# A change to a kernel

A Trainium2 kernel in Tile for eight cores. Each change is traced through the code before it is run; then its result is given, and at the end why.

## The inputs

From the reference program:

~~~python
kernel_name = 'mk_conv_preact_d1_conv_nchw128_15c5c1'
_drawn_inputs = setup_float32
def setup_float32(seed: int = 0):
    np.random.seed(seed)
    _w = jnp.asarray
    def _rec_inputs():
        import jax
        import jax.numpy as jnp
        _gk = jax.random.key(0)
        x = -9.26e-05 + 0.9999 * jax.random.normal(jax.random.fold_in(_gk, 1), (128, 128, 48, 48), jnp.float32)
        return x
    x = _rec_inputs()
    def _L0_conv_setup():
        import jax, jax.numpy as jnp
        import numpy as np
        B, H, W = (128, 48, 48)
        CEN_IN, CEN_OUT, DIR_IN, DIR_OUT, CEN_K, DIR_K = (32, 32, 24, 24, 3, 5)
        C_IN = CEN_IN + 4 * DIR_IN
        def _dwconv(x, k):
            C = x.shape[1]
            return jax.lax.conv_general_dilated(x, k[:, None], window_strides=(1, 1), padding='SAME', dimension_numbers=('NCHW', 'OIHW', 'NCHW'), feature_group_count=C)
        key = jax.random.key(0)
        ks = jax.random.split(key, 8)
        s = 0.1
        return {'x': jax.random.normal(ks[0], (B, C_IN, H, W), dtype=jnp.float32), 'cen_tensor': jax.random.normal(ks[1], (CEN_IN, CEN_K, CEN_K), dtype=jnp.float32) * s, 'dir_tensor': jax.random.normal(ks[2], (DIR_IN, DIR_K), dtype=jnp.float32) * s, 'cen2cen': jax.random.normal(ks[3], (CEN_OUT, CEN_IN), dtype=jnp.float32) * s, 'par2cen': jax.random.normal(ks[4], (CEN_OUT, DIR_IN), dtype=jnp.float32) * s, 'dia2cen': jax.random.normal(ks[5], (CEN_OUT, DIR_IN), dtype=jnp.float32) * s, 'cen2dir': jax.random.normal(ks[6], (DIR_OUT, CEN_IN), dtype=jnp.float32) * s, 'dir2dir': jax.random.normal(ks[7], (DIR_OUT, DIR_IN), dtype=jnp.float32) * s}
    _L0_conv_all = _L0_conv_setup()
    _L0_conv_in = {k: v for k, v in _L0_conv_all.items() if k in ('cen_tensor', 'dir_tensor', 'cen2cen', 'par2cen', 'dia2cen', 'cen2dir', 'dir2dir', )}
    del _L0_conv_all
    return {
        "x": x,
        "L0_conv_cen_tensor": _L0_conv_in["cen_tensor"],
        "L0_conv_dir_tensor": _L0_conv_in["dir_tensor"],
        "L0_conv_cen2cen": _L0_conv_in["cen2cen"],
        "L0_conv_par2cen": _L0_conv_in["par2cen"],
        "L0_conv_dia2cen": _L0_conv_in["dia2cen"],
        "L0_conv_cen2dir": _L0_conv_in["cen2dir"],
        "L0_conv_dir2dir": _L0_conv_in["dir2dir"],
    }
def setup_float32(seed=0):
    import zlib
    import numpy as np
    out = dict(_drawn_inputs(seed))
    spreads = {}
    factors = {}
    for name, (base, spread) in spreads.items():
        noise = np.random.default_rng([zlib.crc32(name.encode()), seed]).standard_normal(out[name].shape)
        drawn = base * np.exp(spread * noise) if base else spread * noise
        out[name] = jnp.asarray(drawn.astype(out[name].dtype))
    for name, factor in factors.items():
        out[name] = (out[name] * factor).astype(out[name].dtype)
    return out
def setup_inputs():
    return {k: jnp.asarray(v).astype(jnp.bfloat16) for k, v in setup_float32(0).items()}
~~~

## The kernel

This version passes the check below.

~~~python
import numpy as np
from concourse import mybir
import concourse.bass as bass
from concourse.expressions import smin, smax
from concourse.libnrt import PhysicalAddress, logical_to_physical_core_id, get_dma_mask_from_physical
bf = mybir.dt.bfloat16
f32 = mybir.dt.float32
ET = mybir.EngineType
AF = mybir.ActivationFunctionType
OP = mybir.AluOpType
HW = 2304
NSLOT = 21
OWN = 3
NBUF = 4
STAG = 3
RING = 3
EXCL = {0: ()}
for _s in range(1, 20):
    EXCL[_s] = (1,) if _s % 4 == 0 else (4 + (_s - _s // 4) % 4,)
EXCL[20] = (5, 6, 7)
ACTIVE = [[c for c in range(8) if c not in EXCL[s] and (c > 0 or s < OWN)] for s in range(NSLOT)]
FIRST_IMG = [1]
for _s in range(NSLOT - 2):
    FIRST_IMG.append(FIRST_IMG[-1] + len(ACTIVE[_s]))
assert FIRST_IMG[-1] + len(ACTIVE[NSLOT - 2]) == 125 and len(ACTIVE[NSLOT - 1]) == 4
def input_shard_spec():
    return {}
def taps():
    c = [(dy, dx) for dy in (-1, 0, 1) for dx in (-1, 0, 1)]
    c.sort(key=lambda t: t != (0, 0))
    lst = [(0, (t[0] + 1) * 3 + t[1] + 1, t[0], t[1]) for t in c]
    dirs = {2: lambda k: (0, k - 2), 3: lambda k: (k - 2, 0), 4: lambda k: (k - 2, k - 2), 1: lambda k: (k - 2, 2 - k)}
    for seg in (2, 3, 4, 1):
        for k in (0, 1, 3, 4, 2):
            lst.append((seg, k) + dirs[seg](k))
    return lst
TAPS = taps()
NT = len(TAPS)
PER = 2 * NT
SEG_C0 = (0, 96, 32, 56, 80)
def image_of(s, core):
    if s == NSLOT - 1:
        return {1: 0, 2: 125, 3: 126, 4: 127}[core]
    return FIRST_IMG[s] + ACTIVE[s].index(core)
def entries(s):
    return [c for c in ACTIVE[s] if c > 0]
def local(ch):
    return ch if ch < 32 else ch - 96 if ch >= 104 else (ch - 32) % 24
def seg_of(ch):
    return 0 if ch < 32 else (2, 3, 4, 1)[(ch - 32) // 24]
def kernel(tc, ins, outs):
    nc = tc.nc
    x = ins["x"]
    out = outs[0]
    ov = out.rearrange("b c h w -> b c (h w)")
    W = {k.replace("L0_conv_", ""): v for k, v in ins.items()}
    pid = nc.sync.partition_id()
    e = np.zeros((32, 8, 128), np.float32)
    for k in range(32):
        e[k, 0, k] = 1
    for j in range(4):
        for k in range(24):
            e[k, 1, 32 + 24 * j + k] = 1
            e[k, 2 + j, 32 + 24 * j + k] = 1
    for q in range(4):
        for k in range(32):
            e[k, 6, 32 * q + k] = 1
            if k < 24:
                e[k, 7, 32 * q + 8 + k] = 1
    consts = nc.inline_tensor(e.astype(mybir.dt.np(bf)))
    fc = np.zeros((128, 128 + 10 + 5), np.float32)
    for ch in range(128):
        for m in range(128):
            if local(ch) // 4 == (m % 32) // 4:
                fc[ch, m] = 0.25
        fc[ch, 128 + 2 * seg_of(ch): 130 + 2 * seg_of(ch)] = 1.0
    for p in range(128):
        l = p % 32
        for s in range(5):
            pad = (s == 1 and l < 8) or (s >= 2 and l >= 24)
            fc[p, 138 + s] = 1.0 if pad else 1e-5
    fcd = nc.inline_tensor(fc)
    with tc.sbuf_pool(name="one", bufs=1) as one, tc.sbuf_pool(name="op", bufs=5) as opool, \
            tc.sbuf_pool(name="sm", bufs=3) as sm, tc.sbuf_pool(name="rv", bufs=1) as rvp, \
            tc.psum_pool(name="cv", bufs=7) as cvp, tc.psum_pool(name="sp", bufs=1) as spp:
        cst = one.tile([32, 8, 128], bf, name="cst")
        fct = one.tile([128, 143], f32, name="fct")
        z = one.tile([32, 7, 4, 32], bf, name="z")
        zt = one.tile([32, 14], bf, name="zt")
        tapv = one.tile([128, 19], f32, name="tapv")
        at = [one.tile([128, 128], bf, name=f"at{s}") for s in range(5)]
        wt = [one.tile([128, 128], bf, name=f"wt{t}") for t in range(NT)]
        raws = [one.tile([128, 5, 16, 48], bf, name=f"raw{k}") for k in range(NBUF)]
        ress = [one.tile([128, HW], bf, name=f"res{k}") for k in range(NBUF)]
        dummy = one.tile([128, 1], f32, name="dummy")
        def image_ap(i):
            if i == NSLOT - 1:
                idx = smin(smin(smax(1000 * pid - 1000, 0), pid + 123), 127)
            else:
                idx = pid + (FIRST_IMG[i] - (0 if i < OWN else 1))
                for sk in EXCL[i]:
                    idx = idx - smin(smax(pid - sk, 0), 1)
            return x[bass.ds(idx, 1)]
        def load(i):
            raw, res = raws[i % NBUF], ress[i % NBUF]
            b = image_ap(i)
            cond = None if i < OWN else (pid > 0)
            if i == 0:
                for h in range(2):
                    src = bass.AP(b.tensor, b.offset + 1152 * h, [[HW, 128], [1, 1152]])
                    nc.sync.dma_start(out=res[:, 1152 * h:1152 * h + 1152], in_=src)
            else:
                nc.sync.dma_start(out=res[:], in_=b.rearrange("b c h w -> (b c) (h w)"), cond=cond)
            if i < NSLOT - 1:
                for s in (0, 2, 3, 4, 1):
                    src = bass.AP(b.tensor, b.offset + (SEG_C0[s] * HW - 96), [[576, 4], [HW, 32], [1, 768]])
                    dst = raw[:, s].rearrange("p a b -> p (a b)")
                    nc.sync.dma_start(out=dst, in_=src, cond=cond)
                return
            for s0, ns, c0, cs in ((0, 2, 0, 96), (2, 3, 32, 24)):
                for q in range(4):
                    r0, r1 = max(12 * q - 2, 0), min(12 * q + 14, 48)
                    l0 = r0 - (12 * q - 2)
                    n = (r1 - r0) * 48
                    src = bass.AP(b.tensor, b.offset + (c0 * HW + r0 * 48), [[HW, 32], [cs * HW, ns], [1, n]])
                    dst = raw[32 * q:32 * q + 32, s0:s0 + ns, l0:l0 + r1 - r0, :].rearrange("p s a b -> p s (a b)")
                    nc.sync.dma_start(out=dst, in_=src, cond=cond)
        bns = {}
        def bn(i, k):
            if k == 0:
                bns[i] = sm.tile([128, 6, 6], f32, name="bn")
            nc.vector.bn_stats(out=bns[i][:, k], in_=ress[i % NBUF][:, 384 * k:384 * k + 384])
        def aggr(i):
            mv = sm.tile([128, 2], f32, name="mv")
            st = sm.tile([128, 5, 2], f32, name="st")
            nc.vector.bn_aggr(out=mv[:], in_=bns.pop(i)[:].rearrange("p a b -> p (a b)"))
            nc.vector.scalar_tensor_tensor(out=mv[:, 1:2], in0=mv[:, 0:1], scalar=mv[:, 0:1], in1=mv[:, 1:2], op0=OP.mult, op1=OP.add)
            nc.vector.tensor_tensor(out=st[:], in0=fct[:, 128:138].rearrange("p (a b) -> p a b", b=2),
                                    in1=mv[:].unsqueeze(1).broadcast_to([128, 5, 2]), op=OP.mult)
            return st
        def stats_mm(st):
            sp = spp.tile([128, 5, 2], f32, name="sp")
            nc.tensor.matmul(sp[:].rearrange("p a b -> p (a b)"), fct[:, 0:128], st[:].rearrange("p a b -> p (a b)"), start=True, stop=True)
            return sp
        def post1(sp):
            m2 = sm.tile([128, 5], f32, name="m2")
            sd = sm.tile([128, 5], f32, name="sd")
            mean = sm.tile([128, 5], f32, name="mean")
            nc.vector.tensor_copy(out=mean[:], in_=sp[:, :, 0])
            nc.vector.scalar_tensor_tensor(out=m2[:], in0=mean[:], scalar=-1.0, in1=mean[:], op0=OP.mult, op1=OP.mult)
            nc.vector.tensor_tensor(out=m2[:], in0=sp[:, :, 1], in1=m2[:], op=OP.add)
            nc.vector.scalar_tensor_tensor(out=m2[:], in0=m2[:], scalar=0.0, in1=fct[:, 138:143], op0=OP.max, op1=OP.add)
            nc.scalar.sqrt(out=sd[:], in_=m2[:])
            return mean, sd
        def post2(i, mean, sd, order):
            raw = raws[i % NBUF]
            rs = sm.tile([128, 5], f32, name="rs")
            nbias = sm.tile([128, 5], f32, name="nbias")
            nc.vector.reciprocal(out=rs[:], in_=sd[:])
            nc.vector.scalar_tensor_tensor(out=nbias[:], in0=mean[:], scalar=-1.0, in1=rs[:], op0=OP.mult, op1=OP.mult)
            for s, eng in order:
                v = raw[:, s].rearrange("p a b -> p (a b)")
                if eng == "v":
                    nc.vector.tensor_scalar(out=v, in0=v, scalar1=rs[:, s:s + 1], scalar2=nbias[:, s:s + 1], op0=OP.mult, op1=OP.add)
                else:
                    nc.scalar.activation(out=v, in_=v, func=AF.Identity, scale=rs[:, s:s + 1], bias=nbias[:, s:s + 1])
        def setup_dma():
            nc.vector.memset(z[:], 0.0)
            nc.vector.memset(zt[:], 0.0)
            nc.vector.memset(dummy[:], 1.0)
            nc.scalar.dma_start(out=zt[:, 0:9], in_=W["cen_tensor"].rearrange("c a b -> c (a b)"))
            nc.scalar.dma_start(out=zt[0:24, 9:14], in_=W["dir_tensor"][:])
            nc.gpsimd.dma_start(out=cst[:], in_=consts[:])
            for k, nm in enumerate(("cen2cen", "cen2dir", "par2cen", "dir2dir", "dia2cen")):
                o, n = W[nm].shape
                wb = W[nm][:]
                eng = nc.scalar if k < 2 else nc.gpsimd
                eng.dma_start(out=z[0:o, k, :, 0:n], in_=bass.AP(wb.tensor, wb.offset, [[n, o], [0, 4], [1, n]]))
            nc.gpsimd.dma_start(out=fct[:], in_=fcd[:])
            nc.scalar.sqrt(out=dummy[:], in_=dummy[:])
            nc.gpsimd.tensor_copy(out=z[:, 5, :, 8:32], in_=z[:, 3, :, 0:24])
            nc.gpsimd.tensor_copy(out=z[:, 6, :, 8:32], in_=z[:, 4, :, 0:24])
        def setup_w1():
            rep = lambda m: z[:, m].rearrange("p a b -> p (a b)")
            tp = spp.tile([128, 19], f32, name="sp")
            nc.tensor.matmul(tp[:, 0:14], cst[:, 6], zt[:], start=True, stop=True)
            nc.tensor.matmul(tp[:, 14:19], cst[:, 7], zt[:, 9:14], start=True, stop=True)
            nc.scalar.copy(out=tapv[:], in_=tp[:])
            comp = {0: ((0, 0), (1, 1)), 2: ((2, 0), (3, 2)), 3: ((2, 0), (3, 3)), 4: ((4, 0), (3, 4)), 1: ((6, 0), (5, 5))}
            for s in (0, 2, 3, 4, 1):
                ps = cvp.tile([128, 512], f32, name="cv")
                for n, (m, ei) in enumerate(comp[s]):
                    nc.tensor.matmul(ps[:, 0:128], rep(m), cst[:, ei], start=(n == 0), stop=(n == 1))
                nc.scalar.copy(out=at[s][:], in_=ps[:, 0:128])
                if s == 0:
                    tap_weights("a", range(0, 5))
        def tap_weights(eng, ts):
            for t in ts:
                s, k, dy, dx = TAPS[t]
                col = k if s == 0 else (14 + k if s == 1 else 9 + k)
                sc = tapv[:, col:col + 1]
                if eng == "a":
                    nc.scalar.activation(out=wt[t][:], in_=at[s][:], func=AF.Copy, scale=sc)
                else:
                    e = nc.vector if eng == "v" else nc.gpsimd
                    e.tensor_scalar(out=wt[t][:], in0=at[s][:], scalar1=sc, scalar2=None, op0=OP.mult)
        ps_of, o_of = {}, {}
        def step(q, g):
            i, r = divmod(g, PER)
            ch, t = divmod(r, NT)
            raw, res = raws[i % NBUF], ress[i % NBUF]
            if t == 0:
                ps_of[q] = cvp.tile([128, 512], f32, name="cv")
            ps = ps_of[q]
            s, k, dy, dx = TAPS[t]
            ra, rb = 12 * q + 6 * ch, 12 * q + 6 * ch + 6
            a = max(ra, -dy, 0) - ra
            b = min(rb, 48 - dy) - ra
            ca, cb = max(0, -dx), min(48, 48 - dx)
            pv = ps[:, 0:288].rearrange("p (a b) -> p a b", b=48)[:, a:b, ca:cb]
            l = 6 * ch + 2
            rv = raw[32 * q:32 * q + 32, s, l + a + dy:l + b + dy, ca + dx:cb + dx]
            nc.tensor.matmul(pv, wt[t][32 * q:32 * q + 32, :], rv, start=(t == 0), stop=(t == NT - 1))
            if t == NT - 1:
                sl = slice(ra * 48, rb * 48)
                if i == 0:
                    if (i, ch) not in o_of:
                        o_of[(i, ch)] = opool.tile([128, 4, 288], bf, name=f"oh{ch}", bufs=1)
                    ot = o_of[(i, ch)][:, q]
                else:
                    if i not in o_of:
                        o_of[i] = opool.tile([128, HW], bf, name="o")
                    ot = o_of[i][:, sl]
                nc.vector.tensor_tensor(out=ot, in0=ps[:, 0:288], in1=res[:, sl], op=OP.add)
        recv = rvp.tile([128, RING, 7, HW], bf, name="recv")
        def route(arm, core):
            d = logical_to_physical_core_id(arm.logical - arm.logical % 8 + core, 0)
            return dict(pid=PhysicalAddress.from_phys(d, 0).pnc, routing_id=arm.pa.rid,
                        dma_engine_mask=get_dma_mask_from_physical(arm.pa.phys, d))
        def runs(cores):
            out_runs = []
            for c in cores:
                if out_runs and out_runs[-1][-1] == c - 1:
                    out_runs[-1].append(c)
                else:
                    out_runs.append([c])
            return out_runs
        INC = lambda c: 16 if c < 4 else 8
        def exchange(cc, data, half1, credit, s, half=None):
            ents = entries(s)
            b = s % RING
            if half is not None:
                groups = [[c] for c in ents]
            elif s < OWN + 1:
                groups = [[c] for c in ents]
            else:
                groups = runs([c for c in ents if c < 4]) + runs([c for c in ents if c >= 4])
            w = slice(None) if half is None else slice(half * 1152, half * 1152 + 1152)
            for arm in tc.SwitchCoreId([ET.Pool, ET.SP], n=128):
                r = arm.logical % 8
                if r == 0:
                    hv = lambda img: ov[img].rearrange("c (q k n) -> c k q n", q=4, k=2)[:, half]
                    if half is not None:
                        for q in range(4):
                            nc.sync.dma_start(out=hv(image_of(s, 0))[:, q], in_=o_of[(0, half)][:, q])
                    elif s < OWN:
                        nc.sync.dma_start(out=ov[image_of(s, 0)], in_=o_of[s][:])
                    cc.wait_entry_barrier(synchronizes=[])
                    for g in groups:
                        n = len(g)
                        for c in g:
                            sem = (half1 if half else data[b])[c - 1]
                            cc.wait_inc(sem, INC(c), acquire=[recv[:, b, c - 1, w]])
                        img = image_of(s, g[0])
                        if [image_of(s, c) for c in g] != list(range(img, img + n)):
                            for c in g:
                                nc.sync.dma_start(out=ov[image_of(s, c)], in_=recv[:, b, c - 1])
                        elif half is not None:
                            nc.sync.dma_start(out=hv(img), in_=recv[:, b, g[0] - 1, w].rearrange("p (q n) -> p q n", q=4))
                        else:
                            nc.sync.dma_start(out=ov[img:img + n].rearrange("b c f -> c b f"), in_=recv[:, b, g[0] - 1:g[0] - 1 + n])
                    if half != 0:
                        for c in ents:
                            if any(c in ACTIVE[s2] for s2 in range(s + RING, NSLOT, RING)):
                                cc.remote_sem_update(credit[b], **route(arm, c), release=[recv[:, b, c - 1]])
                elif r in ents:
                    if any(r in ACTIVE[s2] for s2 in range(s - RING, -1, -RING)):
                        cc.wait_inc(credit[b], INC(r), block_collective=True)
                    sem = (half1 if half else data[b])[r - 1]
                    src = o_of[s][:] if half is None else o_of[(0, half)][:].rearrange("p a b -> p (a b)")
                    cc.remote_dma(recv[:, b, r - 1, w], src, remote_sem=sem, **route(arm, 0))
                else:
                    cc.wait_entry_barrier(synchronizes=[])
        STEADY = ((0, "v"), (2, "a"), (3, "a"), (4, "a"), (1, "a"))
        FIRST = ((0, "v"), (2, "a"), (3, "v"), (4, "a"), (1, "v"))
        N = NSLOT
        with tc.manual_schedule(engines={ET.PE, ET.DVE, ET.Activation, ET.Pool}), \
                tc.collective(replica_groups=[list(range(8))], shared_outs=[recv[:]], sems=8 * RING + 7,
                              alternate_barrier_sems=True) as cc:
            sems = list(cc.sems)
            data = [sems[7 * b:7 * b + 7] for b in range(RING)]
            half1 = sems[7 * RING:7 * RING + 7]
            credit = sems[7 * RING + 7:]
            send = lambda s, half=None: exchange(cc, data, half1, credit, s, half)
            setup_dma()
            load(0)
            load(1)
            load(2)
            setup_w1()
            for k in range(6):
                bn(0, k)
            st = aggr(0)
            tap_weights("p", range(19, NT))
            tap_weights("a", range(5, 9))
            tap_weights("v", range(9, 13))
            nc.gpsimd.memset(ress[3][:], 0.0)
            nc.gpsimd.memset(raws[3][:], 0.0)
            ms = post1(stats_mm(st))
            post2(0, *ms, FIRST)
            tap_weights("v", range(13, 19))
            BN_AT = (9, 12, 15, 18, 21, 24)
            for t in range(PER * N + 3 * STAG):
                i, r = divmod(t, PER)
                if i < N:
                    if r == 12 and i + 3 < N:
                        load(i + 3)
                    if i + 1 < N:
                        if r in BN_AT:
                            bn(i + 1, BN_AT.index(r))
                        if r == 27:
                            st = aggr(i + 1)
                        if r == 38:
                            ms = post1(stats_mm(st))
                        if r == 44:
                            post2(i + 1, *ms, STEADY)
                for q in range(4):
                    g = t - STAG * q
                    if 0 <= g < PER * N:
                        step(q, g)
                if t == NT + 3 * STAG:
                    send(0, 0)
                if r == 10 and i >= 1:
                    send(i - 1, 1 if i == 1 else None)
            send(N - 1)
~~~

## The check

Each version is built for the chip and then run in the instruction-level simulator with its race detector on. The run must end, and the outputs must be finite and agree with the reference within bounds. A version can fail by a data race, a semaphore race, a deadlock, NaN or inf, wrong values, a read of memory that it has not written, or a refusal by the build. The simulator fills memory that was never written with NaN and refuses most reads of bytes that still belong to an earlier tile. Tile gives a tile its slot at its first write; tiles of one tag take their slots in the order in which the code first writes them, while other ready work may be reordered; a deadlock over slots is found when the kernel is built.

## Change 1, to the kernel above

~~~diff
--- before.py
+++ after.py
@@ -12,42 +12,37 @@
 NSLOT = 21
 OWN = 3
 NBUF = 4
-STAG = 3
+LAG = 10
 RING = 3
-EXCL = {0: ()}
-for _s in range(1, 20):
-    EXCL[_s] = (1,) if _s % 4 == 0 else (4 + (_s - _s // 4) % 4,)
-EXCL[20] = (5, 6, 7)
-ACTIVE = [[c for c in range(8) if c not in EXCL[s] and (c > 0 or s < OWN)] for s in range(NSLOT)]
-FIRST_IMG = [1]
-for _s in range(NSLOT - 2):
-    FIRST_IMG.append(FIRST_IMG[-1] + len(ACTIVE[_s]))
-assert FIRST_IMG[-1] + len(ACTIVE[NSLOT - 2]) == 125 and len(ACTIVE[NSLOT - 1]) == 4
+NT = 9
+NCH = 6
+PER = NT * NCH
+def active_sets():
+    sets = []
+    for s in range(NSLOT):
+        far = [4, 5, 6, 7] if s == 0 else [4] if s == NSLOT - 1 else [c for c in (4, 5, 6, 7) if c != 4 + s % 4]
+        sets.append(([0] if s < OWN else []) + [1, 2, 3] + far)
+    return sets
+ACTIVE = active_sets()
+FIRST_IMG = [sum(len(a) for a in ACTIVE[:s]) for s in range(NSLOT + 1)]
+assert FIRST_IMG[-1] == 128
 def input_shard_spec():
     return {}
-def taps():
-    c = [(dy, dx) for dy in (-1, 0, 1) for dx in (-1, 0, 1)]
-    c.sort(key=lambda t: t != (0, 0))
-    lst = [(0, (t[0] + 1) * 3 + t[1] + 1, t[0], t[1]) for t in c]
-    dirs = {2: lambda k: (0, k - 2), 3: lambda k: (k - 2, 0), 4: lambda k: (k - 2, k - 2), 1: lambda k: (k - 2, 2 - k)}
-    for seg in (2, 3, 4, 1):
-        for k in (0, 1, 3, 4, 2):
-            lst.append((seg, k) + dirs[seg](k))
+SEG_C0 = {"h": 32, "v": 56, "d1": 80, "d2": 104}
+OFFS = {"h": lambda k: (0, k - 2), "v": lambda k: (k - 2, 0), "d1": lambda k: (k - 2, k - 2), "d2": lambda k: (k - 2, 2 - k)}
+def taps(q):
+    if q == 0:
+        lst = [(t, t // 3 - 1, t % 3 - 1) for t in range(9)]
+    else:
+        a, b = (("h", "v"), ("v", "d1"), ("d1", "d2"))[q - 1]
+        lst = [(k,) + OFFS[a](k) for k in range(5)] + [(5 + n,) + OFFS[b](k) for n, k in enumerate((0, 1, 3, 4))]
+    lst.sort(key=lambda t: (t[1], t[2]) != (0, 0))
     return lst
-TAPS = taps()
-NT = len(TAPS)
-PER = 2 * NT
-SEG_C0 = (0, 96, 32, 56, 80)
+TAPS = [taps(q) for q in range(4)]
 def image_of(s, core):
-    if s == NSLOT - 1:
-        return {1: 0, 2: 125, 3: 126, 4: 127}[core]
     return FIRST_IMG[s] + ACTIVE[s].index(core)
 def entries(s):
     return [c for c in ACTIVE[s] if c > 0]
-def local(ch):
-    return ch if ch < 32 else ch - 96 if ch >= 104 else (ch - 32) % 24
-def seg_of(ch):
-    return 0 if ch < 32 else (2, 3, 4, 1)[(ch - 32) // 24]
 def kernel(tc, ins, outs):
     nc = tc.nc
     x = ins["x"]
@@ -55,76 +50,51 @@
     ov = out.rearrange("b c h w -> b c (h w)")
     W = {k.replace("L0_conv_", ""): v for k, v in ins.items()}
     pid = nc.sync.partition_id()
-    e = np.zeros((32, 8, 128), np.float32)
+    e = np.zeros((32, 9, 128), np.float32)
     for k in range(32):
         e[k, 0, k] = 1
+        e[k, 6, k] = 1
     for j in range(4):
         for k in range(24):
-            e[k, 1, 32 + 24 * j + k] = 1
-            e[k, 2 + j, 32 + 24 * j + k] = 1
-    for q in range(4):
-        for k in range(32):
-            e[k, 6, 32 * q + k] = 1
-            if k < 24:
-                e[k, 7, 32 * q + 8 + k] = 1
+            ch = 32 + 24 * j + k
+            e[k, 1, ch] = 1
+            e[k, 2 + j, ch] = 1
+            first = j == ch // 32 - 1
+            e[k, 7 if first else 8, ch] = 1
     consts = nc.inline_tensor(e.astype(mybir.dt.np(bf)))
-    fc = np.zeros((128, 128 + 10 + 5), np.float32)
-    for ch in range(128):
-        for m in range(128):
-            if local(ch) // 4 == (m % 32) // 4:
-                fc[ch, m] = 0.25
-        fc[ch, 128 + 2 * seg_of(ch): 130 + 2 * seg_of(ch)] = 1.0
-    for p in range(128):
-        l = p % 32
-        for s in range(5):
-            pad = (s == 1 and l < 8) or (s >= 2 and l >= 24)
-            fc[p, 138 + s] = 1.0 if pad else 1e-5
+    fc = np.kron(np.eye(32), np.full((4, 4), 0.25)).astype(np.float32)
     fcd = nc.inline_tensor(fc)
     with tc.sbuf_pool(name="one", bufs=1) as one, tc.sbuf_pool(name="op", bufs=5) as opool, \
             tc.sbuf_pool(name="sm", bufs=3) as sm, tc.sbuf_pool(name="rv", bufs=1) as rvp, \
             tc.psum_pool(name="cv", bufs=7) as cvp, tc.psum_pool(name="sp", bufs=1) as spp:
-        cst = one.tile([32, 8, 128], bf, name="cst")
-        fct = one.tile([128, 143], f32, name="fct")
-        z = one.tile([32, 7, 4, 32], bf, name="z")
-        zt = one.tile([32, 14], bf, name="zt")
-        tapv = one.tile([128, 19], f32, name="tapv")
-        at = [one.tile([128, 128], bf, name=f"at{s}") for s in range(5)]
+        cst = one.tile([32, 9, 128], bf, name="cst")
+        fct = one.tile([128, 128], f32, name="fct")
+        z = one.tile([32, 6, 128], bf, name="z")
+        zt = one.tile([32, 3, 9], bf, name="zt")
+        tapv = one.tile([128, NT], f32, name="tapv")
+        eps = one.tile([128, 1], f32, name="eps")
+        dummy = one.tile([128, 1], f32, name="dummy")
+        at = one.tile([128, 128], bf, name="at")
         wt = [one.tile([128, 128], bf, name=f"wt{t}") for t in range(NT)]
-        raws = [one.tile([128, 5, 16, 48], bf, name=f"raw{k}") for k in range(NBUF)]
         ress = [one.tile([128, HW], bf, name=f"res{k}") for k in range(NBUF)]
-        dummy = one.tile([128, 1], f32, name="dummy")
+        xns = [one.tile([128, 48, 48], bf, name=f"xn{k}") for k in range(3)]
         def image_ap(i):
+            idx = pid + FIRST_IMG[i]
+            for c in range(8):
+                if c not in ACTIVE[i]:
+                    idx = idx - smin(smax(pid - c, 0), 1)
             if i == NSLOT - 1:
-                idx = smin(smin(smax(1000 * pid - 1000, 0), pid + 123), 127)
-            else:
-                idx = pid + (FIRST_IMG[i] - (0 if i < OWN else 1))
-                for sk in EXCL[i]:
-                    idx = idx - smin(smax(pid - sk, 0), 1)
+                idx = smin(idx, 127)
             return x[bass.ds(idx, 1)]
         def load(i):
-            raw, res = raws[i % NBUF], ress[i % NBUF]
+            res = ress[i % NBUF]
             b = image_ap(i)
-            cond = None if i < OWN else (pid > 0)
             if i == 0:
                 for h in range(2):
                     src = bass.AP(b.tensor, b.offset + 1152 * h, [[HW, 128], [1, 1152]])
                     nc.sync.dma_start(out=res[:, 1152 * h:1152 * h + 1152], in_=src)
             else:
-                nc.sync.dma_start(out=res[:], in_=b.rearrange("b c h w -> (b c) (h w)"), cond=cond)
-            if i < NSLOT - 1:
-                for s in (0, 2, 3, 4, 1):
-                    src = bass.AP(b.tensor, b.offset + (SEG_C0[s] * HW - 96), [[576, 4], [HW, 32], [1, 768]])
-                    dst = raw[:, s].rearrange("p a b -> p (a b)")
-                    nc.sync.dma_start(out=dst, in_=src, cond=cond)
-                return
-            for s0, ns, c0, cs in ((0, 2, 0, 96), (2, 3, 32, 24)):
-                for q in range(4):
-                    r0, r1 = max(12 * q - 2, 0), min(12 * q + 14, 48)
-                    l0 = r0 - (12 * q - 2)
-                    n = (r1 - r0) * 48
-                    src = bass.AP(b.tensor, b.offset + (c0 * HW + r0 * 48), [[HW, 32], [cs * HW, ns], [1, n]])
-                    dst = raw[32 * q:32 * q + 32, s0:s0 + ns, l0:l0 + r1 - r0, :].rearrange("p s a b -> p s (a b)")
-                    nc.sync.dma_start(out=dst, in_=src, cond=cond)
+                nc.sync.dma_start(out=res[:], in_=b.rearrange("b c h w -> (b c) (h w)"), cond=None if i < OWN else (pid > 0))
         bns = {}
         def bn(i, k):
             if k == 0:
@@ -132,106 +102,97 @@
             nc.vector.bn_stats(out=bns[i][:, k], in_=ress[i % NBUF][:, 384 * k:384 * k + 384])
         def aggr(i):
             mv = sm.tile([128, 2], f32, name="mv")
-            st = sm.tile([128, 5, 2], f32, name="st")
             nc.vector.bn_aggr(out=mv[:], in_=bns.pop(i)[:].rearrange("p a b -> p (a b)"))
             nc.vector.scalar_tensor_tensor(out=mv[:, 1:2], in0=mv[:, 0:1], scalar=mv[:, 0:1], in1=mv[:, 1:2], op0=OP.mult, op1=OP.add)
-            nc.vector.tensor_tensor(out=st[:], in0=fct[:, 128:138].rearrange("p (a b) -> p a b", b=2),
-                                    in1=mv[:].unsqueeze(1).broadcast_to([128, 5, 2]), op=OP.mult)
-            return st
-        def stats_mm(st):
-            sp = spp.tile([128, 5, 2], f32, name="sp")
-            nc.tensor.matmul(sp[:].rearrange("p a b -> p (a b)"), fct[:, 0:128], st[:].rearrange("p a b -> p (a b)"), start=True, stop=True)
+            return mv
+        def stats_mm(mv):
+            sp = spp.tile([128, 2], f32, name="sp")
+            nc.tensor.matmul(sp[:], fct[:], mv[:], start=True, stop=True)
             return sp
-        def post1(sp):
-            m2 = sm.tile([128, 5], f32, name="m2")
-            sd = sm.tile([128, 5], f32, name="sd")
-            mean = sm.tile([128, 5], f32, name="mean")
-            nc.vector.tensor_copy(out=mean[:], in_=sp[:, :, 0])
-            nc.vector.scalar_tensor_tensor(out=m2[:], in0=mean[:], scalar=-1.0, in1=mean[:], op0=OP.mult, op1=OP.mult)
-            nc.vector.tensor_tensor(out=m2[:], in0=sp[:, :, 1], in1=m2[:], op=OP.add)
-            nc.vector.scalar_tensor_tensor(out=m2[:], in0=m2[:], scalar=0.0, in1=fct[:, 138:143], op0=OP.max, op1=OP.add)
-            nc.scalar.sqrt(out=sd[:], in_=m2[:])
-            return mean, sd
-        def post2(i, mean, sd, order):
-            raw = raws[i % NBUF]
-            rs = sm.tile([128, 5], f32, name="rs")
-            nbias = sm.tile([128, 5], f32, name="nbias")
-            nc.vector.reciprocal(out=rs[:], in_=sd[:])
-            nc.vector.scalar_tensor_tensor(out=nbias[:], in0=mean[:], scalar=-1.0, in1=rs[:], op0=OP.mult, op1=OP.mult)
-            for s, eng in order:
-                v = raw[:, s].rearrange("p a b -> p (a b)")
+        def post(sp):
+            ms = sm.tile([128, 2], f32, name="ms")
+            var = sm.tile([128, 1], f32, name="var")
+            rs = sm.tile([128, 1], f32, name="rs")
+            nbias = sm.tile([128, 1], f32, name="nbias")
+            nc.vector.tensor_copy(out=ms[:], in_=sp[:])
+            nc.vector.scalar_tensor_tensor(out=var[:], in0=ms[:, 0:1], scalar=ms[:, 0:1], in1=ms[:, 1:2], op0=OP.mult, op1=OP.subtract)
+            nc.vector.tensor_scalar(out=var[:], in0=var[:], scalar1=0.0, scalar2=None, op0=OP.min)
+            nc.scalar.activation(out=var[:], in_=var[:], func=AF.Sqrt, scale=-1.0, bias=eps[:])
+            nc.vector.reciprocal(out=rs[:], in_=var[:])
+            nc.vector.scalar_tensor_tensor(out=nbias[:], in0=ms[:, 0:1], scalar=-1.0, in1=rs[:], op0=OP.mult, op1=OP.mult)
+            return rs, nbias
+        def norm(i, rs, nbias, parts):
+            for eng, r0, r1 in parts:
+                src = ress[i % NBUF][:, 48 * r0:48 * r1]
+                dst = xns[i % 3][:, r0:r1].rearrange("p a b -> p (a b)")
                 if eng == "v":
-                    nc.vector.tensor_scalar(out=v, in0=v, scalar1=rs[:, s:s + 1], scalar2=nbias[:, s:s + 1], op0=OP.mult, op1=OP.add)
-                else:
-                    nc.scalar.activation(out=v, in_=v, func=AF.Identity, scale=rs[:, s:s + 1], bias=nbias[:, s:s + 1])
+                    nc.vector.tensor_scalar(out=dst, in0=src, scalar1=rs[:], scalar2=nbias[:], op0=OP.mult, op1=OP.add)
+                else:
+                    nc.scalar.activation(out=dst, in_=src, func=AF.Identity, scale=rs[:], bias=nbias[:])
         def setup_dma():
             nc.vector.memset(z[:], 0.0)
             nc.vector.memset(zt[:], 0.0)
-            nc.vector.memset(dummy[:], 1.0)
-            nc.scalar.dma_start(out=zt[:, 0:9], in_=W["cen_tensor"].rearrange("c a b -> c (a b)"))
-            nc.scalar.dma_start(out=zt[0:24, 9:14], in_=W["dir_tensor"][:])
+            nc.vector.memset(eps[:], 1e-5)
+            nc.scalar.sqrt(out=dummy[:], in_=eps[:])
+            nc.scalar.dma_start(out=zt[:, 0], in_=W["cen_tensor"].rearrange("c a b -> c (a b)"))
+            nc.scalar.dma_start(out=zt[0:24, 1, 0:5], in_=W["dir_tensor"][:])
             nc.gpsimd.dma_start(out=cst[:], in_=consts[:])
-            for k, nm in enumerate(("cen2cen", "cen2dir", "par2cen", "dir2dir", "dia2cen")):
-                o, n = W[nm].shape
+            nc.gpsimd.dma_start(out=fct[:], in_=fcd[:])
+            nc.scalar.dma_start(out=z[:, 0, 0:32], in_=W["cen2cen"][:])
+            nc.scalar.dma_start(out=z[0:24, 1, 0:32], in_=W["cen2dir"][:])
+            for nm, c0 in (("par2cen", 32), ("dia2cen", 80)):
                 wb = W[nm][:]
-                eng = nc.scalar if k < 2 else nc.gpsimd
-                eng.dma_start(out=z[0:o, k, :, 0:n], in_=bass.AP(wb.tensor, wb.offset, [[n, o], [0, 4], [1, n]]))
-            nc.gpsimd.dma_start(out=fct[:], in_=fcd[:])
-            nc.scalar.sqrt(out=dummy[:], in_=dummy[:])
-            nc.gpsimd.tensor_copy(out=z[:, 5, :, 8:32], in_=z[:, 3, :, 0:24])
-            nc.gpsimd.tensor_copy(out=z[:, 6, :, 8:32], in_=z[:, 4, :, 0:24])
-        def setup_w1():
-            rep = lambda m: z[:, m].rearrange("p a b -> p (a b)")
-            tp = spp.tile([128, 19], f32, name="sp")
-            nc.tensor.matmul(tp[:, 0:14], cst[:, 6], zt[:], start=True, stop=True)
-            nc.tensor.matmul(tp[:, 14:19], cst[:, 7], zt[:, 9:14], start=True, stop=True)
+                nc.gpsimd.dma_start(out=z[:, 0, c0:c0 + 48].rearrange("p (a b) -> p a b", a=2),
+                                    in_=bass.AP(wb.tensor, wb.offset, [[24, 32], [0, 2], [1, 24]]))
+            nc.scalar.dma_start(out=z[0:24, 2, 32:56], in_=W["dir2dir"][:])
+            for j in range(1, 4):
+                nc.gpsimd.tensor_copy(out=z[0:24, 2 + j, 32 + 24 * j:56 + 24 * j], in_=z[0:24, 2, 32:56])
+            for d0, d1, s0 in ((5, 7, 0), (7, 9, 3), (2, 3, 2)):
+                nc.gpsimd.tensor_copy(out=zt[0:24, 2, d0:d1], in_=zt[0:24, 1, s0:s0 + d1 - d0])
+        def setup_w():
+            tp = spp.tile([128, NT], f32, name="sp")
+            for n in range(3):
+                nc.tensor.matmul(tp[:], cst[:, 6 + n], zt[:, n], start=(n == 0), stop=(n == 2))
             nc.scalar.copy(out=tapv[:], in_=tp[:])
-            comp = {0: ((0, 0), (1, 1)), 2: ((2, 0), (3, 2)), 3: ((2, 0), (3, 3)), 4: ((4, 0), (3, 4)), 1: ((6, 0), (5, 5))}
-            for s in (0, 2, 3, 4, 1):
-                ps = cvp.tile([128, 512], f32, name="cv")
-                for n, (m, ei) in enumerate(comp[s]):
-                    nc.tensor.matmul(ps[:, 0:128], rep(m), cst[:, ei], start=(n == 0), stop=(n == 1))
-                nc.scalar.copy(out=at[s][:], in_=ps[:, 0:128])
-                if s == 0:
-                    tap_weights("a", range(0, 5))
+            ps = cvp.tile([128, 512], f32, name="cv")
+            for n in range(6):
+                nc.tensor.matmul(ps[:, 0:128], z[:, n], cst[:, n], start=(n == 0), stop=(n == 5))
+            nc.scalar.copy(out=at[:], in_=ps[:, 0:128])
         def tap_weights(eng, ts):
             for t in ts:
-                s, k, dy, dx = TAPS[t]
-                col = k if s == 0 else (14 + k if s == 1 else 9 + k)
-                sc = tapv[:, col:col + 1]
+                sc = tapv[:, t:t + 1]
                 if eng == "a":
-                    nc.scalar.activation(out=wt[t][:], in_=at[s][:], func=AF.Copy, scale=sc)
+                    nc.scalar.activation(out=wt[t][:], in_=at[:], func=AF.Copy, scale=sc)
                 else:
                     e = nc.vector if eng == "v" else nc.gpsimd
-                    e.tensor_scalar(out=wt[t][:], in0=at[s][:], scalar1=sc, scalar2=None, op0=OP.mult)
+                    e.tensor_scalar(out=wt[t][:], in0=at[:], scalar1=sc, scalar2=None, op0=OP.mult)
         ps_of, o_of = {}, {}
         def step(q, g):
-            i, r = divmod(g, PER)
-            ch, t = divmod(r, NT)
-            raw, res = raws[i % NBUF], ress[i % NBUF]
-            if t == 0:
-                ps_of[q] = cvp.tile([128, 512], f32, name="cv")
-            ps = ps_of[q]
-            s, k, dy, dx = TAPS[t]
-            ra, rb = 12 * q + 6 * ch, 12 * q + 6 * ch + 6
+            gc, n = divmod(g, NT)
+            i, c = divmod(gc, NCH)
+            xn, res = xns[i % 3], ress[i % NBUF]
+            if q == 0 and n == 0:
+                ps_of[gc] = cvp.tile([128, 512], f32, name="cv")
+            ps = ps_of[gc]
+            t, dy, dx = TAPS[q][n]
+            ra, rb = 8 * c, 8 * c + 8
             a = max(ra, -dy, 0) - ra
             b = min(rb, 48 - dy) - ra
             ca, cb = max(0, -dx), min(48, 48 - dx)
-            pv = ps[:, 0:288].rearrange("p (a b) -> p a b", b=48)[:, a:b, ca:cb]
-            l = 6 * ch + 2
-            rv = raw[32 * q:32 * q + 32, s, l + a + dy:l + b + dy, ca + dx:cb + dx]
-            nc.tensor.matmul(pv, wt[t][32 * q:32 * q + 32, :], rv, start=(t == 0), stop=(t == NT - 1))
-            if t == NT - 1:
-                sl = slice(ra * 48, rb * 48)
+            pv = ps[:, 0:384].rearrange("p (a b) -> p a b", b=48)[:, a:b, ca:cb]
+            rv = xn[32 * q:32 * q + 32, ra + a + dy:ra + b + dy, ca + dx:cb + dx]
+            nc.tensor.matmul(pv, wt[t][32 * q:32 * q + 32, :], rv, start=(q == 0 and n == 0), stop=(q == 3 and n == NT - 1))
+            if q == 3 and n == NT - 1:
                 if i == 0:
-                    if (i, ch) not in o_of:
-                        o_of[(i, ch)] = opool.tile([128, 4, 288], bf, name=f"oh{ch}", bufs=1)
-                    ot = o_of[(i, ch)][:, q]
+                    h = c // 3
+                    if (0, h) not in o_of:
+                        o_of[(0, h)] = opool.tile([128, 1152], bf, name=f"oh{h}", bufs=1)
+                    ot = o_of[(0, h)][:, 384 * (c % 3):384 * (c % 3) + 384]
                 else:
                     if i not in o_of:
                         o_of[i] = opool.tile([128, HW], bf, name="o")
-                    ot = o_of[i][:, sl]
-                nc.vector.tensor_tensor(out=ot, in0=ps[:, 0:288], in1=res[:, sl], op=OP.add)
+                    ot = o_of[i][:, 384 * c:384 * c + 384]
+                nc.vector.tensor_tensor(out=ot, in0=ps[:, 0:384], in1=res[:, 384 * c:384 * c + 384], op=OP.add)
         recv = rvp.tile([128, RING, 7, HW], bf, name="recv")
         def route(arm, core):
             d = logical_to_physical_core_id(arm.logical - arm.logical % 8 + core, 0)
@@ -259,10 +220,8 @@
             for arm in tc.SwitchCoreId([ET.Pool, ET.SP], n=128):
                 r = arm.logical % 8
                 if r == 0:
-                    hv = lambda img: ov[img].rearrange("c (q k n) -> c k q n", q=4, k=2)[:, half]
                     if half is not None:
-                        for q in range(4):
-                            nc.sync.dma_start(out=hv(image_of(s, 0))[:, q], in_=o_of[(0, half)][:, q])
+                        nc.sync.dma_start(out=ov[image_of(s, 0)][:, w], in_=o_of[(0, half)][:])
                     elif s < OWN:
                         nc.sync.dma_start(out=ov[image_of(s, 0)], in_=o_of[s][:])
                     cc.wait_entry_barrier(synchronizes=[])
@@ -276,7 +235,7 @@
                             for c in g:
                                 nc.sync.dma_start(out=ov[image_of(s, c)], in_=recv[:, b, c - 1])
                         elif half is not None:
-                            nc.sync.dma_start(out=hv(img), in_=recv[:, b, g[0] - 1, w].rearrange("p (q n) -> p q n", q=4))
+                            nc.sync.dma_start(out=ov[img][:, w], in_=recv[:, b, g[0] - 1, w])
                         else:
                             nc.sync.dma_start(out=ov[img:img + n].rearrange("b c f -> c b f"), in_=recv[:, b, g[0] - 1:g[0] - 1 + n])
                     if half != 0:
@@ -287,12 +246,10 @@
                     if any(r in ACTIVE[s2] for s2 in range(s - RING, -1, -RING)):
                         cc.wait_inc(credit[b], INC(r), block_collective=True)
                     sem = (half1 if half else data[b])[r - 1]
-                    src = o_of[s][:] if half is None else o_of[(0, half)][:].rearrange("p a b -> p (a b)")
+                    src = o_of[s][:] if half is None else o_of[(0, half)][:]
                     cc.remote_dma(recv[:, b, r - 1, w], src, remote_sem=sem, **route(arm, 0))
                 else:
                     cc.wait_entry_barrier(synchronizes=[])
-        STEADY = ((0, "v"), (2, "a"), (3, "a"), (4, "a"), (1, "a"))
-        FIRST = ((0, "v"), (2, "a"), (3, "v"), (4, "a"), (1, "v"))
         N = NSLOT
         with tc.manual_schedule(engines={ET.PE, ET.DVE, ET.Activation, ET.Pool}), \
                 tc.collective(replica_groups=[list(range(8))], shared_outs=[recv[:]], sems=8 * RING + 7,
@@ -306,39 +263,36 @@
             load(0)
             load(1)
             load(2)
-            setup_w1()
+            setup_w()
             for k in range(6):
                 bn(0, k)
-            st = aggr(0)
-            tap_weights("p", range(19, NT))
-            tap_weights("a", range(5, 9))
-            tap_weights("v", range(9, 13))
+            mv = aggr(0)
+            tap_weights("a", (4, 2, 0))
+            tap_weights("p", (7, 8))
             nc.gpsimd.memset(ress[3][:], 0.0)
-            nc.gpsimd.memset(raws[3][:], 0.0)
-            ms = post1(stats_mm(st))
-            post2(0, *ms, FIRST)
-            tap_weights("v", range(13, 19))
-            BN_AT = (9, 12, 15, 18, 21, 24)
-            for t in range(PER * N + 3 * STAG):
+            tap_weights("v", (1, 3, 5, 6))
+            rs_nb = post(stats_mm(mv))
+            norm(0, *rs_nb, (("v", 0, 16), ("a", 16, 32), ("v", 32, 48)))
+            BN_AT = (4, 8, 12, 16, 20, 24)
+            for t in range(PER * N + 3 * LAG):
                 i, r = divmod(t, PER)
-                if i < N:
-                    if r == 12 and i + 3 < N:
-                        load(i + 3)
-                    if i + 1 < N:
-                        if r in BN_AT:
-                            bn(i + 1, BN_AT.index(r))
-                        if r == 27:
-                            st = aggr(i + 1)
-                        if r == 38:
-                            ms = post1(stats_mm(st))
-                        if r == 44:
-                            post2(i + 1, *ms, STEADY)
+                if r == 44 and i + 3 < N:
+                    load(i + 3)
+                if i + 1 < N:
+                    if r in BN_AT:
+                        bn(i + 1, BN_AT.index(r))
+                    if r == 26:
+                        mv = aggr(i + 1)
+                    if r == 32:
+                        rs_nb = post(stats_mm(mv))
+                    if r == 36:
+                        norm(i + 1, *rs_nb, (("a", 0, 48),))
                 for q in range(4):
-                    g = t - STAG * q
+                    g = t - LAG * q
                     if 0 <= g < PER * N:
                         step(q, g)
-                if t == NT + 3 * STAG:
+                if t == 3 * NT + 3 * LAG:
                     send(0, 0)
-                if r == 10 and i >= 1:
+                if r == 3 * LAG + 3 and i >= 1:
                     send(i - 1, 1 if i == 1 else None)
             send(N - 1)
~~~

### Trace

1. The hunks in order.
   - Constants: `LAG = 10`, `NT = 9`, `NCH = 6`, `PER = 54`. `ACTIVE` and `FIRST_IMG` are rebuilt, and taps become one list of nine per 32-channel row group.
   - Constant tables: `e` has nine planes and `fc` becomes a 128x128 group average.
   - Tiles: `raws` goes and three `xns` come in. `wt` has nine tiles, `at` is one tile, `z` and `zt` are reshaped.
   - `image_ap` and `load`: a new index; only `ress` is loaded.
   - Statistics, `post`, `norm`: one column per channel; `xns[i % 3]` is written.
   - Setup: weights are built with one `at`.
   - `step`: four row groups accumulate into one `cv` bank per 8-row chunk.
   - Exchange: half layout is contiguous columns.
   - Main loop: new positions for loads, statistics and sends.

2. Image indices. Slot 0 has 8 cores, slots 1 and 2 have 7, slots 3 to 19 have 6, slot 20 has 4: 8 + 14 + 102 + 4 = 128, as asserted. Could a load leave x? An active core subtracts one per inactive lower core, which gives its rank. In slot 19, `FIRST_IMG` is 118 and pid adds at most 7. In slot 20, pid 7 gives 124 + 7 - 3 = 128, and `idx = smin(idx, 127)` closes it.

3. Tap weights. Row group 1 is channels 32-63: h for 24, v for 8. Group 2 is v 16, d1 16; group 3 is d1 8, d2 24. `first = j == ch // 32 - 1` gives 56-63 (j=1, 0) plane 8, 64-79 plane 7, 80-95 plane 8, 96-103 plane 7, 104-127 plane 8. This matches the pairs (h,v), (v,d1), (d1,d2).
   For the second type, the copies `(5, 7, 0), (7, 9, 3), (2, 3, 2)` put k=0,1,3,4 in columns 5-8 and k=2 in column 2. `taps` gives slots 5-8 the offsets for k=0,1,3,4 and shares the centre in slot 2. Columns not named stay zero from `memset(zt)`.

4. Channel mixing. `at[m, ch]` is the sum over n of `z[k, n, m] * e[k, n, ch]`. Plane 0 holds cen2cen at 0-31, par2cen twice at 32-79 and dia2cen twice at 80-127, sent to output k. Plane 1 sends cen2dir to 32+24j+k. Planes 2-5 hold dir2dir at their own 24 columns. `z` has six planes and the loop runs n=0..5. Rows 24-31 of the partial planes are zero from the memset, so every byte is written before it is read. The AP `[[24, 32], [0, 2], [1, 24]]` repeats only its source.

5. Statistics. All segments begin on a multiple of four, so `np.kron(np.eye(32), ...)` averages the same groups as the earlier `local` test. `var` is mean² minus E[x²], held at or below 0, then `AF.Sqrt` with scale -1 and bias 1e-5. For core 0's zero image this is sqrt(1e-5), finite.

6. Bounds in `step`. At c=0, dy=-2: a=2, b=8, rows 0 to 6. At c=5, dy=2: a=0, b=6, rows 42 to 48. The centre tap is sorted first and covers all 384 columns with `start`, before any partial tap. 384 fp32 values are 1536 bytes, inside one 2 KiB bank. M=128 means all four quadrants are cleared and set.

7. Does another `start` clear a live group? Each gc takes its own `cv` tile, one bank. Chunk gc lives from t=9gc to 9gc+38; gc+7 begins at 9gc+63, after the DVE add in program order. Seven slots suffice, and the in-order engines form no cycle.

8. Do two row groups write one bank at the same time? The Trainium skill's PSUM page says different row tiles must not access a bank together and that software must keep them apart. At one t, q0 is in chunk t//9 and q1 in (t-10)//9, never the same.
   At the handover of chunk c, q0's last matmul is at t=9c+8 and q1's first at 9c+10. Between them lie q1, q2, q3, a full round of four, and q0 at 9c+10. q0's matmul at 9c+9 needs the same array rows as the one at 9c+8. The TensorE page states that matmuls start and end in program order.
   The tail is thinnest: with L=1134, q2 ends at L+19 and q3 enters the last chunk at L+21. q3's matmuls at L+19 and L+20 lie between on one row group, and the one at L+19 cannot end before q2's. The ordering argument holds there too. Whether a detector ignores this order and flags any row-tile change is not shown.

9. `xns` and `ress` reuse. `norm(i+1)` at 54i+36 overwrites image i-2, last read at 54(i-1)+29. `load(i+3)` at r=44 overwrites the buffer of image i-1, whose last add is at 54i+29. `bn(i+1)` reads a load issued at r=44 of i-2. `ress[3]` is zeroed before core 0's conditional load, so nothing unwritten is read.

10. Sends. Chunks 0-2 of image 0 end at t=26+30=56; `send(0, 0)` is at 3*9+30=57. Image i-1 ends at 54i+29 and is sent at r=33. The tail stops at r=29 of i=21, so slot 20 is sent once, after the loop. Half h holds rows 24h to 24h+23, columns 1152h onward, matching `w`.

11. Credits under the new sets. Core 5, residue 2: active in 2, 8, 11, 14 (out of 5, 17, 20). Credits go out at 2, 8, 11 and are waited for at 8, 11, 14; at 14 no later slot needs one. Data semaphores are per core and buffer, so a second increment needs the prior credit. Runs such as [4], [6, 7] are consecutive in rank as well. Every core takes the send arm, the core-0 arm or `wait_entry_barrier`.

12. Space shrinks: four raw tiles of 7680 bytes go, three of 4608 come. GpSimd touches SBUF only, and the copies keep their partitions.

13. Forecast: indices, weights, buffers and credits agree. The riskiest new access is row groups sharing one PSUM bank; `LAG = 10` against `NT = 9`, with in-order matmuls, keeps their writes apart. A pass is expected, with a bank race the main alternative.

Verdict before the run: it passes the check (chance of passing: 77 in 100).

### Result

The version failed with a data race.

~~~text
concourse.bass_interp.WorkerRaceCondition: Worker process crashed during simulation: 1 (exit code 1), 2 (exit code 1), 3 (exit code 1), 4 (exit code 1), 5 (exit code 1), 6 (exit code 1), 7 (exit code 1), 8 (exit code 1)
Worker 1 raised bass_rust.PsumBankConflict: PSUM bank conflict (core 0): PE WRITE(cv_218) and the earlier PE WRITE(cv_218) both use PSUM bank 6, partitions 0-31, and nothing orders them: the earlier instruction is PE instruction #37 and engine PE is only synchronized with PE instructions through #19. PSUM collision: two Tensor Engine matmuls from different row tiles (stationary operands at SBUF partitions 0 and 32, tiling mode 32x128) write the same PSUM bank quadrant (partitions 0-127 and 0-127) without ordering. The PE array runs different row tiles of one tiling mode concurrently; on trn2 t [cut]
Prior Instruction I-230 :  PE Matmult out=[dt.float32@cv_218_set:[[512, 128], [48, 8], [1, 47]]] in=[dt.bfloat16@xn0_137_set+49:[[2304, 32], [48, 8], [1, 47]], dt.bfloat16@wt8_132_set:[[128, 32], [1, 128]]] start_tensor_calc=False stop_tensor_calc=False tile_size=(32, 128) tile_position=(0, 0) ldweights=False  layer=timed_kernel
Current Instruction I-234 :  PE Matmult out=[dt.float32@cv_218_set:[[512, 128], [1, 384]]] in=[dt.bfloat16@xn0_137_set+73728:[[2304, 32], [1, 384]], dt.bfloat16@wt2_126_set+4096:[[128, 32], [1, 128]]] start_tensor_calc=False stop_tensor_calc=False tile_size=(32, 128) tile_position=(32, 0) ldweights=False  layer=timed_kernel
Prior Instruction Traceback:
File "kernel.py", line 293, in kernel
step(q, g)
File "kernel.py", line 184, in step
nc.tensor.matmul(pv, wt[t][32 * q:32 * q + 32, :], rv, start=(q == 0 and n == 0), stop=(q == 3 and n == NT - 1))
~~~

## Trying a fix

Two matmuls on PE write tile cv_218, bank 6, unordered. I-230 (PE #37, wt8, xn0 from partition 0) is row tile (0, 0); I-234 (wt2, start partition 32) is row tile (32, 0). PE is synchronized with itself only through #19; the text is cut after "on trn2 t". The change made `ps = ps_of[gc]` one bank for all four q. Step 8 saw the sharing but took queue order for enough: with LAG = 10, q0 ends chunk 0 at t=8 and q1 enters at t=10, with no wait between. Handovers q1-q2 and q2-q3 repeat it. A repair must give each row group its own bank and sum outside PSUM, where DVE takes one PSUM input per instruction. Adding waits at each handover would need round trips through another engine. Setup's accumulations stay on partitions 0-31.

~~~diff
--- before.py
+++ after.py
@@ -167,12 +167,12 @@
                     e = nc.vector if eng == "v" else nc.gpsimd
                     e.tensor_scalar(out=wt[t][:], in0=at[:], scalar1=sc, scalar2=None, op0=OP.mult)
-        ps_of, o_of = {}, {}
+        ps_of, o_of, acc_of = {}, {}, {}
         def step(q, g):
             gc, n = divmod(g, NT)
             i, c = divmod(gc, NCH)
             xn, res = xns[i % 3], ress[i % NBUF]
-            if q == 0 and n == 0:
-                ps_of[gc] = cvp.tile([128, 512], f32, name="cv")
-            ps = ps_of[gc]
+            if n == 0:
+                ps_of[q] = cvp.tile([128, 512], f32, name="cv")
+            ps = ps_of[q]
             t, dy, dx = TAPS[q][n]
             ra, rb = 8 * c, 8 * c + 8
@@ -182,5 +182,10 @@
             pv = ps[:, 0:384].rearrange("p (a b) -> p a b", b=48)[:, a:b, ca:cb]
             rv = xn[32 * q:32 * q + 32, ra + a + dy:ra + b + dy, ca + dx:cb + dx]
-            nc.tensor.matmul(pv, wt[t][32 * q:32 * q + 32, :], rv, start=(q == 0 and n == 0), stop=(q == 3 and n == NT - 1))
+            nc.tensor.matmul(pv, wt[t][32 * q:32 * q + 32, :], rv, start=(n == 0), stop=(n == NT - 1))
+            if q < 3 and n == NT - 1:
+                if q == 0:
+                    acc_of[gc] = opool.tile([128, 384], f32, name="acc")
+                prev = res[:, 384 * c:384 * c + 384] if q == 0 else acc_of[gc][:]
+                nc.vector.tensor_tensor(out=acc_of[gc][:], in0=ps[:, 0:384], in1=prev, op=OP.add)
             if q == 3 and n == NT - 1:
                 if i == 0:
@@ -193,5 +198,5 @@
                         o_of[i] = opool.tile([128, HW], bf, name="o")
                     ot = o_of[i][:, 384 * c:384 * c + 384]
-                nc.vector.tensor_tensor(out=ot, in0=ps[:, 0:384], in1=res[:, 384 * c:384 * c + 384], op=OP.add)
+                nc.vector.tensor_tensor(out=ot, in0=ps[:, 0:384], in1=acc_of.pop(gc)[:], op=OP.add)
         recv = rvp.tile([128, RING, 7, HW], bf, name="recv")
         def route(arm, core):
~~~

Each cv tile now sees one row group, and its bank changes hands only after a DVE read. Every group's centre tap starts all 384 columns. Four groups run at once, against seven slots. An acc tile lives from t=9c+8 to 9c+38, so four are live at most, against five slots; they take 7680 bytes per partition, less than the removed raw tiles left. The sum stays fp32. The remaining risk is an exchange or value fault that the early stop hid. Chance of passing: 87 in 100.

The patched version passed the check.

The run passes with one `cv` bank per row group, so both the reported hand-over and the later ones are gone. It was not run on a chip. The patch cures the fault. It gives up accumulating the four groups in PSUM, at the cost of three more DVE adds and an `acc` tile per chunk. The try's "must give each row group its own bank" is too strict, and waits at each handover need not go "through another engine": an engine can wait on a semaphore that its own earlier instruction increments on completion. The forecast's "only after a DVE read" is too wide: `setup_w` frees its `cv` tile through `nc.scalar.copy(out=at[:], in_=ps[:, 0:128])`.

## Why change 1 failed

The deciding rule is in the message and on the Trainium skill's PSUM page: different row tiles may not access one bank at the same time, and software must order them. Tile adds only queue order between two TensorE instructions that write one tile.

Before the change, `ps_of[q]` gave each row tile its own bank, and a DVE add read it before the slot could pass to another tile.

On a chip, concurrent row tiles in one bank are harmful (error or wrong sums). Whether this pair would overlap is unclear: q=0's matmul at t=9 stands between on the same array rows. Not run.

The trace in hindsight. Step 8 went wrong. It asked the right question and quoted the rule that software must keep row tiles apart, then closed it with "matmuls start and end in program order". Start and end order is not non-overlap: the TensorE page describes different row tiles starting about 4 ns apart and running together. Step 8 replaced the required synchronization by a timing argument through q0's matmul at 9c+9.

It also counted only the steady state and the tail. At chunk 0, q1 to q3 have not begun at t=8 and t=9, so just two matmuls, q0's at t=9 and t=10, separate the reported pair.

Step 8's open remark about the detector, and step 13's "a bank race the main alternative", named the failure but did not decide by it. Step 13's claim that `LAG = 10` with in-order matmuls "keeps their writes apart" repeats the error of step 8.

The patched version keeps `LAG = 10` and passes, so the spacing itself needed no change once the banks were separate. Steps 2 to 6 hold in that run, apart from step 6's single `start` per chunk, which is now one per row group.

To carry over. When a change lets matmuls from different row tiles write the same quadrant of one PSUM bank, look for a completion wait at every hand-over, or give each row tile its own bank; program order and a spacing in loop steps do not supply one.
